# A change to a kernel

A Trainium2 kernel in raw Bass. Each change is traced through the code before it is run; then its result is given, and at the end why.

## The inputs

From the reference program:

~~~python
kernel_name = 'mk_prb_d1_jaxref_r8_d2275f'
_drawn_inputs = setup_inputs
def setup_inputs(seed: int=0):
    np.random.seed(seed)
    _w = jnp.asarray
    def _L0_attn_setup():
        import jax, jax.numpy as jnp
        import numpy as np
        B, S, E, H = (2, 256, 128, 8)
        DH = E // H
        F = DH // 2
        key = jax.random.key(seed)
        ks = jax.random.split(key, 7)
        sc = E ** (-0.5)
        return {'x': jax.random.normal(ks[0], (B, S, E), dtype=jnp.float32), 'Wq': jax.random.normal(ks[1], (E, E), dtype=jnp.float32) * sc, 'Wk': jax.random.normal(ks[2], (E, E), dtype=jnp.float32) * sc, 'Wv': jax.random.normal(ks[3], (E, E), dtype=jnp.float32) * sc, 'norm_w': jnp.ones((H, DH), dtype=jnp.float32), 'Wo': jax.random.normal(ks[4], (E, E), dtype=jnp.float32) * sc, 'bo': jnp.zeros((E,), dtype=jnp.float32), 'diff_weight': jnp.float32(0.2)}
    _L0_attn_in = _L0_attn_setup()
    def _L0_ffn_setup():
        import jax, jax.numpy as jnp
        import numpy as np
        D_MODEL, FF_DIM = (128, 256)
        N_SHARED, N_ROUTED, TOP_K = (1, 8, 2)
        BATCH, SEQ = (2, 256)
        key = jax.random.key(seed)
        ks = jax.random.split(key, 8)
        init = lambda k, shape: jax.random.normal(k, shape, jnp.float32) * 0.02
        x = jax.random.normal(ks[0], (BATCH, SEQ, D_MODEL), jnp.float32)
        Wg = init(ks[1], (D_MODEL, N_ROUTED))
        Ws1 = init(ks[2], (D_MODEL, FF_DIM))
        Ws3 = init(ks[3], (D_MODEL, FF_DIM))
        Ws2 = init(ks[4], (FF_DIM, D_MODEL))
        We1 = init(ks[5], (N_ROUTED, D_MODEL, FF_DIM))
        We3 = init(ks[6], (N_ROUTED, D_MODEL, FF_DIM))
        We2 = init(ks[7], (N_ROUTED, FF_DIM, D_MODEL))
        return {'x': x, 'Wg': Wg, 'Ws1': Ws1, 'Ws3': Ws3, 'Ws2': Ws2, 'We1': We1, 'We3': We3, 'We2': We2}
    _L0_ffn_in = _L0_ffn_setup()
    _d = {'L0_attn_x': _L0_attn_in['x'], 'L0_attn_Wq': _L0_attn_in['Wq'], 'L0_attn_Wk': _L0_attn_in['Wk'], 'L0_attn_Wv': _L0_attn_in['Wv'], 'L0_attn_norm_w': _L0_attn_in['norm_w'], 'L0_attn_Wo': _L0_attn_in['Wo'], 'L0_attn_bo': _L0_attn_in['bo'], 'L0_attn_diff_weight': _L0_attn_in['diff_weight'], 'L0_ffn_Wg': _L0_ffn_in['Wg'], 'L0_ffn_Ws1': _L0_ffn_in['Ws1'], 'L0_ffn_Ws3': _L0_ffn_in['Ws3'], 'L0_ffn_Ws2': _L0_ffn_in['Ws2'], 'L0_ffn_We1': _L0_ffn_in['We1'], 'L0_ffn_We3': _L0_ffn_in['We3'], 'L0_ffn_We2': _L0_ffn_in['We2']}
    _x0 = _d['L0_attn_x']
    _d['L0_attn_x'] = jax.random.normal(jax.random.fold_in(jax.random.key(seed), 1), (8, 512, 128), dtype=_x0.dtype)
    del _x0
    return _d
def setup_inputs(seed=0):
    import zlib
    import numpy as np
    out = dict(_drawn_inputs(seed))
    spreads = {'L0_attn_norm_w': (1.0, 0.2), 'L0_attn_bo': (0.0, 0.1)}
    factors = {'L0_ffn_Wg': 8.0,
     'L0_ffn_Ws1': 8.0,
     'L0_ffn_Ws3': 8.0,
     'L0_ffn_Ws2': 8.0,
     'L0_ffn_We1': 8.0,
     'L0_ffn_We3': 8.0,
     'L0_ffn_We2': 8.0}
    for name, (base, spread) in spreads.items():
        noise = np.random.default_rng([zlib.crc32(name.encode()), seed]).standard_normal(out[name].shape)
        drawn = base * np.exp(spread * noise) if base else spread * noise
        out[name] = jnp.asarray(drawn.astype(out[name].dtype))
    for name, factor in factors.items():
        out[name] = (out[name] * factor).astype(out[name].dtype)
    return out
~~~

## The kernel

This version passes the check below. Parts that the changes do not touch are left out, as marked.

~~~python
import concourse.bass as bass
from concourse import mybir
from contextlib import ExitStack
def differential_attention_moe_block(
    nc: bass.Bass,
    x_in: bass.AP,
    Wq: bass.AP,
    Wk: bass.AP,
    Wv: bass.AP,
    norm_w: bass.AP,
    Wo: bass.AP,
    bo: bass.AP,
# ... lines 13 to 21 left out
):
# ... lines 23 to 28 left out
    BATCH, SEQ, D = x_in.shape
    H, DH = norm_w.shape
    MAPS = 2
    FD = DH // MAPS
    HM = H * MAPS
    E = We1.shape[0]
    FF = We1.shape[2]
    TOPK, SHARED = 2, 1
    P = 128
    QT = SEQ // P
    PARTS = 3
    TERMS = PARTS * PARTS * FD
    ROWS = TERMS + PARTS
# ... lines 42 to 44 left out
    GROUPS = HM // 4
    TILES = HM * QT
    UNITS = HM * QT // 2
    VW = 32
    NP = 8
    NHB = 4
    FC = FF // P
    CH = (E + SHARED) * FC
    RCH = E * FC
# ... lines 54 to 59 stand in the diff
    m_scr = nc.dram_tensor("m_scr", (2, PARTS, HM, SEQ), bf16, kind="Internal").ap()
    w_scr = nc.dram_tensor("w_scr", (2, E * SEQ), f32, kind="Internal").ap()
    ctx = ExitStack()
    with ctx:
        def sb(name, shape, dt=f32):
            return ctx.enter_context(nc.sbuf_tensor(name, shape, dt))
# ... lines 66 to 70 left out
        ident_b = sb("ident_b", [P, P], bf16)
# ... lines 72 to 79 left out
        bos = sb("bos", [P, 1])
# ... lines 81 to 85 left out
        half = sb("half", [P, QT])
        one = sb("one", [P, 1])
        scrap = sb("scrap", [P, 1])
        rank = sb("rank", [P, QT, E])
        xin = sb("xin", [P, QT, D])
        xc = sb("xc", [P, QT, D])
        sq = sb("sq", [P, QT, D])
# ... lines 93 to 97 left out
        qparts = sb("qparts", [P, PARTS, SEQ], bf16)
        kparts = sb("kparts", [P, PARTS, SEQ], bf16)
        ones_b = sb("ones_b", [PARTS, SEQ], bf16)
        qop = [sb(f"qop{i}", [ROWS, HM, SEQ], bf16) for i in range(2)]
        kop = [sb(f"kop{i}", [ROWS, HM, SEQ], bf16) for i in range(2)]
        vop = [sb(f"vop{i}", [P, QT, H, VW]) for i in range(2)]
        rowmax = sb("rowmax", [P, HM, QT])
        mpad = sb("mpad", [P, QT, P], bf16)
        mparts = mpad[:, :, 0:PARTS * HM].rearrange("p t (a m) -> p t a m", a=PARTS)
        mres = sb("mres", [P, QT, 2, HM])
        mrows = sb("mrows", [PARTS * HM, SEQ], bf16)
# ... lines 109 to 125 left out
        qres = probs[:, NP - 2, :]
        kres = probs[:, NP - 1, :]
# ... lines 128 to 132 left out
        yT = nT
        res = sb("res", [P, QT, D])
        w_raw = res
        S = [pb(f"S{i}", [P, 2, SEQ]) for i in range(2)]
        ST = [pb(f"ST{i}", [P, SEQ]) for i in range(3)]
        O = pb("O", [P, SEQ])
        s_wraw, s_small, s_wbig = sem("w_raw_loaded"), sem("small_loaded"), sem("w_big_loaded")
        s_id, s_wT, s_wTc, s_const = sem("ident_set"), sem("wT_ready"), sem("wT_copied"), sem("const_steps")
        s_half, s_pad, s_v0, s_w13, s_kone = sem("half_set"), sem("pad_set"), sem("v_set"), sem("w13_split"), sem("k_ones_set")
# ... lines 142 to 144 left out
        s_q, s_k, s_v, s_g = sem("q_ready"), sem("k_ready"), sem("v_ready"), sem("g_ready")
        s_q1, s_k1, s_vc, s_z = sem("q1_ready"), sem("k1_ready"), sem("v_copied"), sem("z_copied")
        s_qr, s_kr, s_q3, s_k3 = sem("q_res"), sem("k_res"), sem("q_split"), sem("k_split")
        s_qst, s_kst, s_ql, s_kl = sem("q_stored"), sem("k_stored"), [sem("q_loaded0"), sem("q_loaded1")], [sem("k_loaded0"), sem("k_loaded1")]
        s_eg, s_tk, s_rwT, s_rwc = sem("gate_exp"), sem("top_steps"), sem("rwT_ready"), sem("rwT_copied")
        s_rws, s_rwb = sem("rw_stored"), [sem(f"rw_loaded{n}") for n in range(NRW)]
        s_s, s_mx, s_ms, s_mT, s_mc = sem("s_ready"), sem("max_ready"), sem("max_split"), sem("mT_ready"), sem("m_copied")
        s_mst, s_ml = sem("m_stored"), sem("m_loaded")
        s_st, s_p, s_av, s_oe = sem("st_ready"), sem("probs_ready"), sem("av_done"), sem("o_copied")
        s_ot, s_on, s_nT, s_nc = sem("oT_ready"), sem("o_steps"), sem("nT_ready"), sem("nT_copied")
        s_h1, s_h3, s_si, s_hm, s_hw = sem("h1_ready"), sem("h3_ready"), sem("silu_ready"), sem("hid_ready"), sem("hidw_ready")
        s_y, s_wo, s_yc, s_u = sem("down_done"), sem("y_ready"), sem("y_copied"), sem("u_ready")
        s_rs, s_rp = sem("ln_pow"), sem("rms_pow")
        s_rank, s_warm, s_ones = sem("rank_set"), sem("table_warm"), sem("ones_set")
        s_hh, s_hl = sem("hh_ready"), sem("hl_ready")
        s_xr, s_out, s_ost = sem("xres_loaded"), sem("res_ready"), sem("out_stored")
        block = ctx.enter_context(nc.Block())
        def batches(eng, attend, ffn):
            attend(0, 0, more=True, behind=False)
            with eng.Fori(0, BATCH // 2 - 1) as i:
                for par in range(2):
                    ffn(2 * i + par, par, more=True, prep=True)
                    attend(2 * i + par + 1, 1 - par, more=True, behind=True)
            ffn(BATCH - 2, 0, more=True, prep=False)
            attend(BATCH - 1, 1, more=False, behind=True)
            ffn(BATCH - 1, 1, more=False, prep=False)
        @block.sync
        def _(sp):
            sp.dma_start(xin[:, :, :], x_in[0].rearrange("(t p) d -> p t d", p=P)).then_inc(s_xin, 16)
            for j, w in enumerate((Wq, Wk, Wv, Wo)):
                sp.dma_start(w_raw[:, j, :], w).then_inc(s_wraw, 16)
            sp.dma_start(nw_col[:, :], norm_w.rearrange("h (e o) -> (h e) o", o=1)).then_inc(s_small, 16)
            sp.dma_start(bo_col[:, :], bo.rearrange("(d o) -> d o", o=1)).then_inc(s_small, 16)
            sp.dma_start(dw_col[:, :], diff_weight.partition_broadcast(P)).then_inc(s_small, 16)
            sp.dma_start(wg[:, :], Wg).then_inc(s_small, 16)
            sp.dma_start(w2[:, 0, :, :], Ws2.rearrange("(c f) d -> f c d", f=P)).then_inc(s_wbig, 16)
            for c in range(FC):
                sp.dma_start(w2[:, 1:, c, :], We2[:, c * P:(c + 1) * P, :].rearrange("e f d -> f e d"))\
                  .then_inc(s_wbig, 16)
            def load_x(x):
                sp.wait_ge(s_ln, LN_STEPS * (x - 1) + 3)
                sp.dma_start(xin[:, :, :], x_in[x].rearrange("(t p) d -> p t d", p=P)).then_inc(s_xin, 16)
            def lay_qk(x, par):
                sp.wait_ge(s_q3, 3 * x + 3)
                sp.dma_start(q_scr[par].rearrange("a p t -> p a t"), qparts[:, :, :]).then_inc(s_qst, 16)
                sp.wait_ge(s_k3, 3 * x + 3)
                sp.dma_start(k_scr[par, 0:PARTS].rearrange("a p t -> p a t"), kparts[:, :, :]).then_inc(s_kst, 16)
                sp.dma_start(k_scr[par, PARTS:].rearrange("a p t -> p a t"), kparts[:, 0:PARTS - 1, :])\
                  .then_inc(s_kst, 16)
                R = PARTS * FD
                sp.wait_ge(s_qst, 16 * x + 16)
                for r in range(PARTS):
                    sp.dma_start(qop[par][r * R:(r + 1) * R, :, :],
                                 q_scr[par].rearrange("a (f m) t -> (a f) m t", m=HM)).then_inc(s_ql[par], 16)
                sp.wait_ge(s_kst, 32 * x + 32)
                for r in range(PARTS):
# ... lines 201 to 211 stand in the diff
            def load_rw(x, par):
                sp.wait_ge(s_rws, 16 * x + 16)
                sp.wait_ge(s_hw, RCH * x)
                for e in range(NRW):
                    sp.dma_start(rwb[:, e, :], w_scr[par, e * SEQ:(e + 1) * SEQ].partition_broadcast(P))\
                      .then_inc(s_rwb[e], 16)
            def load_res(b):
                sp.dma_start(res[:, :, :], x_in[b].rearrange("(t p) d -> p t d", p=P)).then_inc(s_xr, 16)
            load_x(1)
            sp.wait_ge(s_ones, 1)
            for i in range(2):
                sp.dma_start(kop[i][TERMS:ROWS, :, :], ones_b[:, :].unsqueeze(1).to_broadcast([PARTS, HM, SEQ]))\
# ... lines 224 to 232 stand in the diff
                sp.wait_ge(s_out, b + 1)
                sp.dma_start(out[b].rearrange("(t p) d -> p t d", p=P), res[:, :, :]).then_inc(s_ost, 16)
            def attend(b, par, more, behind):
                if behind:
                    store_out(b - 1)
                    sp.wait_ge(s_ost, 16 * b)
                    load_res(b)
            def ffn(b, par, more, prep):
                if prep:
# ... lines 242 to 248 stand in the diff
                if more:
                    load_rw(b + 1, 1 - par)
            batches(sp, attend, ffn)
            store_out(BATCH - 1)
            sp.wait_ge(s_ost, 16 * BATCH)
        @block.gpsimd
        def _(gp):
            nc.gpsimd.memset(half[:, :], -0.5).then_inc(s_half, 1)
            nc.gpsimd.memset(one[:, :], 1.0).then_inc(s_half, 1)
            nc.gpsimd.memset(ident[:, :], 0.0).then_inc(s_id, 1)
            nc.gpsimd.memset(ident_b[:, :], 0.0).then_inc(s_id, 1)
            gp.wait_ge(s_id, 2)
            for m in (ident, ident_b):
                nc.gpsimd.affine_select(out=m[:, :], in_=m[:, :], compare_op=ALU.not_equal, fill=1.0, base=0,
                                        pattern=[[-1, P]], channel_multiplier=1).then_inc(s_id, 1)
            def split(x, n, s_res, s_parts, parts, r):
                if n == 0:
                    gp.wait_ge(s_res, x + 1)
                    nc.gpsimd.tensor_tensor(parts[:, 1, :], r, ones, ALU.mult).then_inc(s_parts, 1)
# ... lines 268 to 270 left out
                if n == 2:
                    gp.wait_ge(s_parts, 3 * x + 2)
                    nc.gpsimd.tensor_tensor(parts[:, 2, :], r, ones, ALU.mult).then_inc(s_parts, 1)
            def split_q(x, n):
                split(x, n, s_qr, s_q3, qparts, qres)
            def split_k(x, n):
                split(x, n, s_kr, s_k3, kparts, kres)
            def split_x(x, par):
                gp.wait_ge(s_xTc, x + 1)
                nc.gpsimd.tensor_tensor(xh[par][:, :], xT[:, :], ones, ALU.mult).then_inc(s_xs, 1)
# ... lines 281 to 289 left out
            def norm_pow(x):
                gp.wait_ge(s_ln, LN_STEPS * x + 6)
                nc.gpsimd.tensor_tensor(ln_s[:, 4, :], ln_s[:, 3, :], half[:, :], ALU.pow).then_inc(s_rs, 1)
            def rms_pow(b):
                gp.wait_ge(s_on, OE_STEPS * b + 4 * QT + 3)
                nc.gpsimd.tensor_tensor(o_st[:, 0, :], o_st[:, 1, :], half[:, :], ALU.pow).then_inc(s_rp, 1)
# ... lines 296 to 303 left out
            nc.gpsimd.memset(mpad[:, :, :], 0.0).then_inc(s_pad, 1)
# ... lines 305 to 332 left out
            def ffn(b, par, more, prep):
                for c in range(CH):
# ... lines 335 to 338 left out
                    if c >= SHARED * FC:
# ... lines 340 to 342 left out
                        gp.wait_ge(s_hm, CH * b + c + 1)
                        nc.gpsimd.tensor_tensor(hid[:, c % NHB, :], hid[:, c % NHB, :], rwb[:, e % NRW, :],
                                                ALU.mult).then_inc(s_hw, 1)
# ... lines 346 to 349 left out
                if prep:
                    gp.wait_ge(s_h3, CH * (b + 1))
# ... lines 352 to 354 left out
        def _(act):
            def copy_xT(x):
                act.wait_ge(s_xT, x + 1)
                if x is not 0:
                    act.wait_ge(s_xs, 2 * x)
                    act.wait_ge(s_g, x)
                nc.scalar.activation(xT[:, :], ST[1][:, :], ACT.Copy).then_inc(s_xTc, 1)
            def copy_q(x):
                act.wait_ge(s_q, x + 1)
                if x is not 0:
                    act.wait_ge(s_qst, 16 * x)
                nc.scalar.activation(qparts[:, 0, :], ST[2][:, :], ACT.Copy).then_inc(s_q1, 1)
            def copy_k(x):
                act.wait_ge(s_k, x + 1)
                if x is not 0:
                    act.wait_ge(s_kst, 32 * x)
                nc.scalar.activation(kparts[:, 0, :], ST[0][:, :], ACT.Copy).then_inc(s_k1, 1)
            def copy_v(x, par):
                act.wait_ge(s_v, x + 1)
                nc.scalar.activation(vop[par][:, :, :, 0:DH],
                                     ST[1][:, :].rearrange("p (t h e) -> p t h e", t=QT, h=H),
                                     ACT.Copy).then_inc(s_vc, 1)
            def copy_z(x, bank):
                act.wait_ge(s_g, x + 1)
                nc.scalar.activation(zg[:, :, :].rearrange("p t e -> p (t e)"), ST[bank][:, 0:QT * E], ACT.Copy)\
                   .then_inc(s_z, 1)
            def gate_exp(x):
                act.wait_ge(s_z, x + 1)
                act.wait_ge(s_tk, TOP_STEPS * x)
                nc.scalar.activation(eg[:, :, :], zg[:, :, :], ACT.Exp, scale=-1.0).then_inc(s_eg, 1)
            def copy_rwT(x, bank=0):
# ... lines 386 to 395 stand in the diff
                nc.scalar.activation(wqkvT[:, j, :].rearrange("p (f m) -> p m f", m=HM),
                                     ST[0][:, j * P:(j + 1) * P].rearrange("p (m f) -> p m f", m=HM),
                                     ACT.Copy).then_inc(s_wTc, 1)
            nc.scalar.activation(wqkvT[:, 2, :], ST[0][:, 2 * P:3 * P], ACT.Copy).then_inc(s_wTc, 1)
            copy_xT(0)
# ... lines 401 to 403 left out
            copy_v(0, 0)
            copy_z(0, 2)
            gate_exp(0)
            copy_xT(1)
            copy_q(1)
# ... lines 409 to 432 stand in the diff
            def round_hid(b, c):
                if c < SHARED * FC:
                    act.wait_ge(s_hm, CH * b + c + 1)
                else:
                    act.wait_ge(s_hw, RCH * b + c - SHARED * FC + 1)
                if c >= 2:
                    act.wait_ge(s_y, CH * b + c - 1)
                nc.scalar.activation(hh[:, c % 2, :], hid[:, c % NHB, :], ACT.Copy).then_inc(s_hh, 1)
            def load_rw(b, par, e):
                act.wait_ge(s_hw, RCH * b + (e - NRW + 1) * FC)
                act.dma_start(rwb[:, e % NRW, :], w_scr[par, e * SEQ:(e + 1) * SEQ].partition_broadcast(P))\
                   .then_inc(s_rwb[e % NRW], 16)
            def ffn(b, par, more, prep):
                for c in range(CH):
                    if c >= 2:
                        round_hid(b, c - 2)
                    act.wait_ge(s_h1, CH * b + c + 1)
                    if c >= 2:
                        act.wait_ge(s_hm, CH * b + c - 1)
                    nc.scalar.activation(sil[:, c % 2, :], S[c % 2][:, 0, :], ACT.Silu).then_inc(s_si, 1)
                    e = c // 2 - SHARED + 2
                    if c % 2 == 0 and NRW <= e < E:
                        load_rw(b, par, e)
# ... lines 456 to 462 stand in the diff
                        if c == 6:
                            copy_q(b + 2)
                        if c == 7:
                            copy_k(b + 2)
                        if c == 9:
                            copy_v(b + 2, par)
                        if c == 11:
                            copy_z(b + 2, 1)
                    if c == 15:
                        act.wait_ge(s_nT, b + 1)
# ... lines 473 to 481 stand in the diff
            V = nc.vector
            def step(ins, s, n):
                ins.then_inc(s, 1)
                dve.wait_ge(s, n)
            def per_tile(col, width):
                return col.unsqueeze(2).to_broadcast([P, col.shape[1], width])
            def chained(makes, s, at, waits):
                def link(n, make):
                    def run():
                        if n:
                            dve.wait_ge(s, at + n)
                        if n in waits:
                            waits[n]()
                        make().then_inc(s, 1)
                    return run
                return [link(n, make) for n, make in enumerate(makes)]
            def norm_steps(x, first=False):
                def loaded():
                    dve.wait_ge(s_xin, 16 * x + 16)
                def free():
                    if not first:
# ... lines 503 to 505 left out
                return chained([
                    lambda: V.reduce_sum(ln_s[:, 0, :], xin[:, :, :], AX),
                    lambda: V.tensor_scalar(ln_s[:, 1, :], ln_s[:, 0, :], -1.0 / D, None, ALU.mult),
                    lambda: V.tensor_tensor(xc[:, :, :], xin[:, :, :], per_tile(ln_s[:, 1, :], D), ALU.add),
                    lambda: V.tensor_tensor(sq[:, :, :], xc[:, :, :], xc[:, :, :], ALU.mult),
                    lambda: V.reduce_sum(ln_s[:, 2, :], sq[:, :, :], AX),
                    lambda: V.tensor_scalar(ln_s[:, 3, :], ln_s[:, 2, :], 1.0 / D, LN_EPS, ALU.mult, ALU.add),
                    lambda: V.tensor_tensor(xn[:, :, :], xc[:, :, :], per_tile(ln_s[:, 4, :], D), ALU.mult),
                ], s_ln, LN_STEPS * x, {0: loaded, 2: free, 6: rooted})
            def residue(x, s_first, s_done, s_parts, parts, r, bank):
                dve.wait_ge(s_first, x + 1)
                if x is not 0:
                    dve.wait_ge(s_parts, 3 * x)
                V.tensor_tensor(r, ST[bank][:, :], parts[:, 0, :], ALU.subtract).then_inc(s_done, 1)
            def top_steps(x):
                at = TOP_STEPS * x
                T = [tk[:, n, :, :] for n in range(9)]
                C = [tks[:, n, :] for n in range(8)]
                def st(n, make):
                    def run():
                        if n == 1:
                            dve.wait_ge(s_eg, x + 1)
                        else:
                            dve.wait_ge(s_tk, at + n - 1)
                        if n == TOP_STEPS and x is not 0:
                            dve.wait_ge(s_rwT, x)
                        make().then_inc(s_tk, 1)
                    return run
                tt, ts = V.tensor_tensor, V.tensor_scalar
                gate, eq, cand, hot1, rest, hot2, hot, kept = T[0], T[1], T[2], T[3], T[4], T[5], T[6], T[7]
                makes = [
                    lambda: ts(T[8], eg[:, :, :], 1.0, None, ALU.add),
# ... lines 538 to 540 left out
                    lambda: tt(cand, eq, rank[:, :, :], ALU.mult),
                    lambda: V.reduce_max(C[1], cand, AX),
                    lambda: tt(hot1, cand, per_tile(C[1], E), ALU.is_equal),
                    lambda: V.scalar_tensor_tensor(out=rest, in0=hot1, scalar=-2.0, in1=gate, op0=ALU.mult, op1=ALU.add),
                    lambda: V.reduce_max(C[2], rest, AX),
                    lambda: tt(eq, rest, per_tile(C[2], E), ALU.is_ge),
                    lambda: tt(cand, eq, rank[:, :, :], ALU.mult),
                    lambda: V.reduce_max(C[3], cand, AX),
                    lambda: tt(hot2, cand, per_tile(C[3], E), ALU.is_equal),
                    lambda: tt(hot, hot1, hot2, ALU.add),
                    lambda: tt(kept, hot, gate, ALU.mult),
                    lambda: tt(C[4], C[0], C[2], ALU.add),
                    lambda: ts(C[5], C[4], float(SHARED + TOPK), None, ALU.mult),
                    lambda: V.reciprocal(C[6], C[5]),
                    lambda: tt(rw[:, :, :], kept, per_tile(C[6], E), ALU.mult),
                ]
                return [st(n + 1, m) for n, m in enumerate(makes)]
# ... lines 558 to 576 stand in the diff
            dve.wait_ge(s_small, 64)
            step(V.tensor_scalar(omd[:, :], dw_col[:, :], -1.0, 1.0, ALU.mult, ALU.add), s_const, 1)
            step(V.tensor_scalar(ndw[:, :], dw_col[:, :], -1.0, None, ALU.mult), s_const, 2)
            step(V.tensor_tensor(wos[:, :], nw_col[:, :], omd[:, :], ALU.mult), s_const, 3)
            step(V.tensor_tensor(bos[:, :], bo_col[:, :], omd[:, :], ALU.mult), s_const, 4)
            dve.wait_ge(s_wTc, 3)
            V.tensor_scalar(woT[:, :], ST[0][:, 3 * P:4 * P], wos[:, 0:1], None, ALU.mult).then_inc(s_woT, 1)
            norm1 = norm_steps(1)
            for run in norm1[:3]:
                run()
            residue(0, s_q1, s_qr, s_q3, qparts, qres, 2)
            residue(0, s_k1, s_kr, s_k3, kparts, kres, 0)
            for n, part in ((1, 1), (3, 2)):
                dve.wait_ge(s_kr if n == 1 else s_k3, 1 if n == 1 else 2)
                V.tensor_copy(kparts[:, part, :], kres).then_inc(s_k3, 1)
                if n == 1:
                    dve.wait_ge(s_k3, 1)
# ... lines 594 to 611 stand in the diff
                V.tensor_tensor(res[:, :, :].rearrange("p t d -> p (t d)"), O[:, :],
                                res[:, :, :].rearrange("p t d -> p (t d)"), ALU.add).then_inc(s_out, 1)
            def attend(b, par, more, behind):
                if more:
                    top = top_steps(b + 1)
                    for u in range(UNITS):
                        row_max(b + 1, u)
                        if behind and u == 1:
                            residual(b - 1)
                        if 4 <= u < 4 + TOP_STEPS:
                            top[u - 4]()
                elif behind:
                    residual(b - 1)
            def unpack_o(b, t):
                o = ST[(2, 0)[t % 2]][:, :].rearrange("p (m c) -> p m c", m=HM)
                second = o_inv[:, :].rearrange("p (h i) -> p h i", i=MAPS)[:, :, 1:2]
                both = o_sc[:, :, :].rearrange("p (h i) e -> p h i e", i=MAPS)
                return [
                    lambda: V.reciprocal(o_inv[:, :].unsqueeze(2), o[:, :, DH:DH + 1]),
                    lambda: V.tensor_scalar(second, second, ndw[:, 0:1], None, ALU.mult),
                    lambda: V.tensor_tensor(o_sc[:, :, :], o[:, :, 0:DH], per_tile(o_inv[:, :], DH), ALU.mult),
                    lambda: V.tensor_tensor(o_n[:, t, :].rearrange("p (h e) -> p h e", h=H), both[:, :, 0, :],
                                            both[:, :, 1, :], ALU.add),
                ]
            def o_steps(b):
                def transposed(t):
                    return lambda: dve.wait_ge(s_ot, QT * b + t + 1)
                def rooted():
                    dve.wait_ge(s_rp, b + 1)
                waits = {4 * t: transposed(t) for t in range(QT)}
                waits[4 * QT + 3] = rooted
                return chained([make for t in range(QT) for make in unpack_o(b, t)] + [
                    lambda: V.tensor_tensor(sq[:, :, :], o_n[:, :, :], o_n[:, :, :], ALU.mult),
                    lambda: V.reduce_sum(o_st[:, 0, :], sq[:, :, :], AX),
                    lambda: V.tensor_scalar(o_st[:, 1, :], o_st[:, 0, :], 1.0 / D, RMS_EPS, ALU.mult, ALU.add),
                    lambda: V.tensor_tensor(o_n[:, :, :], o_n[:, :, :], per_tile(o_st[:, 0, :], D), ALU.mult),
# ... lines 648 to 654 left out
            def rest_hid(b, c):
                dve.wait_ge(s_hh, CH * b + c + 1)
                if c >= 2:
                    dve.wait_ge(s_y, CH * b + c - 1)
                V.tensor_tensor(hl[:, c % 2, :], hid[:, c % NHB, :], hh[:, c % 2, :].bitcast(f32), ALU.subtract)\
                 .then_inc(s_hl, 1)
            def ffn(b, par, more, prep):
# ... lines 662 to 668 stand in the diff
                    dve.wait_ge(s_si, CH * b + c + 1)
                    dve.wait_ge(s_h3, CH * b + c + 1)
                    V.tensor_tensor(hid[:, c % NHB, :], S[c % 2][:, 1, :], sil[:, c % 2, :], ALU.mult)\
                     .then_inc(s_hm, 1)
                    for chain, n in SIDE.get(c, ()):
                        if chain == "o":
                            o[n]()
                        elif prep:
                            norm[n]()
                    if prep and c == 7:
                        residue(b + 2, s_q1, s_qr, s_q3, qparts, qres, 2)
                    if prep and c == 8:
                        residue(b + 2, s_k1, s_kr, s_k3, kparts, kres, 0)
                rest_hid(b, CH - 2)
                rest_hid(b, CH - 1)
# ... lines 684 to 686 left out
        def _(pe):
            mm, tr = nc.tensor.matmul, nc.tensor.transpose
            def tiles_T(dst, src, idn, s):
                for t in range(QT):
                    last = tr(dst[:, t * P:(t + 1) * P], src(t), idn)
                last.then_inc(s, 1)
            def do_xT(x, bank):
                pe.wait_ge(s_ln, LN_STEPS * x + LN_STEPS)
                tiles_T(ST[bank][:, :], lambda t: xn[:, t, :], ident[:, :], s_xT)
            def project(x, j, bank, s):
                pe.wait_ge(s_xTc, x + 1)
                mm(ST[bank][:, :], wqkvT[:, j, :], xT[:, :], start=True, stop=True).then_inc(s, 1)
            def do_v(x, bank):
                for t in range(QT):
                    last = mm(ST[bank][:, t * P:(t + 1) * P], xT[:, t * P:(t + 1) * P], wqkvT[:, 2, :],
                              start=True, stop=True)
                last.then_inc(s_v, 1)
            def do_g(x, bank):
                for t in range(QT):
                    last = mm(ST[bank][:, t * E:(t + 1) * E], xT[:, t * P:(t + 1) * P], wg[:, :],
                              start=True, stop=True)
                last.then_inc(s_g, 1)
# ... lines 709 to 719 stand in the diff
                         kop[par][0:TERMS, u // 2, :], start=True, stop=True)
                if half == 1:
                    ins.then_inc(s_s, 1)
            pe.wait_ge(s_id, 4)
            pe.wait_ge(s_wraw, 64)
            for j in range(4):
                last = tr(ST[0][:, j * P:(j + 1) * P], w_raw[:, j, :], ident[:, :])
            last.then_inc(s_wT, 1)
            do_xT(0, 1)
            pe.wait_ge(s_wTc, 3)
            project(0, 0, 2, s_q)
            pe.wait_ge(s_woT, 1)
            project(0, 1, 0, s_k)
            do_v(0, 1)
# ... lines 734 to 792 stand in the diff
                            s = 4 * (quad - 1) + j
                            pe.wait_ge(s_p, TILES * b + s + 1)
                            mm(O[VW * j:VW * (j + 1), :], vop[par][:, t, (4 * g + j) // MAPS, :],
                               probs[:, s % NP, :], start=(t == 0), stop=(t == QT - 1),
                               tile_position=(0, VW * j)).then_inc(s_av, 1)
            def do_oT(b, t, bank):
                for g in range(GROUPS):
                    last = tr(ST[bank][:, g * P:(g + 1) * P], oT[:, g, t * P:(t + 1) * P], ident[:, :])
                last.then_inc(s_ot, 1)
            def down(b, c):
                pe.wait_ge(s_hl, CH * b + c + 1)
                wh, wl = w2h[:, c // FC, c % FC, :], w2l[:, c // FC, c % FC, :]
                mm(O[:, :], wh, hh[:, c % 2, :], start=(c == 0), stop=False)
                mm(O[:, :], wh, hl[:, c % 2, :], start=False, stop=False)
# ... lines 807 to 819 stand in the diff
                        at = slice(side * FF + c % FC * P, side * FF + c % FC * P + P)
                        dst = S[c % 2][:, side, :]
                        mm(dst, w13h[:, c // FC, at], xh[par][:, :], start=True, stop=False)
                        mm(dst, w13h[:, c // FC, at], xl[par][:, :], start=False, stop=False)
                        mm(dst, w13l[:, c // FC, at], xh[par][:, :], start=False, stop=True).then_inc(s, 1)
                    if c >= LAG:
                        down(b, c - LAG)
# ... lines 827 to 835 stand in the diff
                        do_oT(b, 1, 0)
# ... lines 837 to 843 stand in the diff
                            project(x, 0, 2, s_q)
                        if c == 7:
                            pe.wait_ge(s_on, OE_STEPS * b + 8)
                            project(x, 1, 0, s_k)
                        if c == 9:
                            do_v(x, 1)
                        if c == 11:
                            pe.wait_ge(s_vc, x + 1)
                            do_g(x, 1)
                    if c == 8:
                        pe.wait_ge(s_on, OE_STEPS * b + 4)
                        if prep:
                            pe.wait_ge(s_qr, b + 3)
                        do_oT(b, 2, 2)
                    if c == 10:
                        pe.wait_ge(s_on, OE_STEPS * b + 8)
                        if prep:
                            pe.wait_ge(s_kr, b + 3)
                        do_oT(b, 3, 0)
                    if c == 15:
# ... lines 864 to 869 stand in the diff
            batches(pe, attend, ffn)
            finish(BATCH - 1)
_INS = ['L0_attn_x', 'L0_attn_Wq', 'L0_attn_Wk', 'L0_attn_Wv', 'L0_attn_norm_w', 'L0_attn_Wo', 'L0_attn_bo',
        'L0_attn_diff_weight', 'L0_ffn_Wg', 'L0_ffn_Ws1', 'L0_ffn_Ws3', 'L0_ffn_Ws2', 'L0_ffn_We1', 'L0_ffn_We3',
        'L0_ffn_We2']
# ... lines 875 to 891 left out
~~~

## The check

Each version is built for the chip and then run in the instruction-level simulator with its race detector on. The run must end, and the outputs must be finite and agree with the reference within bounds. A version can fail by a data race, a semaphore race, a deadlock, NaN or inf, wrong values, a read of memory that it has not written, or a refusal by the build. The simulator fills memory that was never written with NaN and refuses most reads of bytes that still belong to an earlier tile. The race detector takes semaphore waits and drains, with what follows from them, as order. Queue order serves between TensorE's matmuls and transposes, except in the row-tile case below; on another engine it does not order a compute instruction's write after an earlier compute instruction's read, whatever the distance. It also counts as data races, when nothing orders them, two engines on one PSUM bank and 32-partition quadrant, reads included; two matmuls from different row tiles of one tiling mode into one bank and quadrant; and two Pool instructions in which different Q7 cores both read or both write the same 16 partitions, the cores being counted from each operand's start partition. A wait on an engine's compute instruction covers its earlier compute instructions. Most reads of SBUF or PSUM bytes last written under another tensor's name are refused, padding included.

## Change 1, to the kernel above

~~~diff
--- before.py
+++ after.py
@@ -54,6 +54,7 @@
     NRW = 4
     NWB = 2
     LAG = 3
+    EARLY = HM // 2
     LN_STEPS, TOP_STEPS, MS_STEPS, OE_STEPS = 7, 19, 5, 4 * QT + 4
     q_scr = nc.dram_tensor("q_scr", (2, PARTS, P, SEQ), bf16, kind="Internal").ap()
     k_scr = nc.dram_tensor("k_scr", (2, 2 * PARTS - 1, P, SEQ), bf16, kind="Internal").ap()
@@ -201,11 +202,11 @@
                     sp.dma_start(kop[par][r * R:(r + 1) * R, :, :],
                                  k_scr[par, r:r + PARTS].rearrange("a (f m) t -> (a f) m t", m=HM))\
                       .then_inc(s_kl[par], 16)
-            def lay_m(x, par):
-                sp.wait_ge(s_mc, x + 1)
+            def lay_m(n, par, m0=0, m1=HM):
+                sp.wait_ge(s_mc, n + 1)
                 sp.dma_start(m_scr[par].rearrange("a m t -> (a m) t"), mrows[:, :]).then_inc(s_mst, 16)
-                sp.wait_ge(s_mst, 16 * x + 16)
-                sp.dma_start(qop[par][TERMS:ROWS, :, :], m_scr[par]).then_inc(s_ml, 16)
+                sp.wait_ge(s_mst, 16 * n + 16)
+                sp.dma_start(qop[par][TERMS:ROWS, m0:m1, :], m_scr[par, :, m0:m1, :]).then_inc(s_ml, 16)
             def store_rw(x, par):
                 sp.wait_ge(s_rwc, x + 1)
                 sp.dma_start(w_scr[par].rearrange("(e t) -> e t", e=E), rwT[:, :]).then_inc(s_rws, 16)
@@ -224,9 +225,10 @@
                   .then_inc(s_kone, 16)
             lay_qk(0, 0)
             lay_qk(1, 1)
-            lay_m(0, 0)
             store_rw(0, 0)
             load_rw(0, 0)
+            lay_m(0, 0, 0, EARLY)
+            lay_m(1, 0, EARLY, HM)
             sp.wait_ge(s_wT, 1)
             load_res(0)
             def store_out(b):
@@ -242,7 +244,7 @@
                     load_x(b + 2)
                 if more:
                     store_rw(b + 1, 1 - par)
-                    lay_m(b + 1, 1 - par)
+                    lay_m(b + 2, 1 - par)
                 if prep:
                     sp.wait_ge(s_st, TILES * (b + 1))
                     lay_qk(b + 2, par)
@@ -386,10 +388,11 @@
                 act.wait_ge(s_rwT, x + 1)
                 act.wait_ge(s_rws, 16 * x)
                 nc.scalar.activation(rwT[:, :], ST[bank][0:E, :], ACT.Copy).then_inc(s_rwc, 1)
-            def copy_m(x, bank):
-                act.wait_ge(s_mT, x + 1)
-                act.wait_ge(s_mst, 16 * x)
-                nc.scalar.activation(mrows[:, :], ST[bank][0:PARTS * HM, 0:SEQ // 2].bitcast(bf16), ACT.Copy)\
+            def copy_m(n, bank, first=False):
+                act.wait_ge(s_mT, n + 1)
+                if not first:
+                    act.wait_ge(s_mst, 16 * n)
+                nc.scalar.activation(mrows[:, :], bank[0:PARTS * HM, 0:SEQ // 2].bitcast(bf16), ACT.Copy)\
                    .then_inc(s_mc, 1)
             act.wait_ge(s_wT, 1)
             for j in range(2):
@@ -409,24 +412,33 @@
             copy_k(1)
             copy_v(1, 1)
             copy_z(1, 2)
-            copy_m(0, 0)
             copy_rwT(0, 1)
+            copy_m(0, ST[0], first=True)
             def warm(func):
                 nc.scalar.activation(scrap[:, :], bos[:, 0:1], func).then_inc(s_warm, 1)
             def attend(b, par, more, behind):
                 if not behind:
                     act.wait_ge(s_w2s, 3)
                 for s in range(TILES):
+                    if behind and s < 2:
+                        act.wait_ge(s_hl, CH * b - 1 + s)
                     act.wait_ge(s_st, TILES * b + s + 1)
                     if s >= NP:
                         act.wait_ge(s_av, TILES * b + s - NP + 1)
                     nc.scalar.activation(probs[:, s % NP, :], ST[s % 3][:, :], ACT.Exp, scale=SCALE).then_inc(s_p, 1)
                     if more and s == 2:
                         gate_exp(b + 1)
-                    if s % 16 == 5 and s > 16:
+                    if behind and s == 1:
+                        copy_y(b - 1)
+                    if not behind and s == 3:
+                        copy_m(1, O)
+                    if s % 16 == 4 and s > 16:
                         copy_o(b, s // 16 - 1)
+                warm(ACT.Silu)
                 copy_o(b, GROUPS - 1)
-                warm(ACT.Silu)
+            def copy_y(b):
+                act.wait_ge(s_wo, b + 1)
+                nc.scalar.activation(yT[:, :], O[:, :], ACT.Identity, bias=bos[:, 0:1]).then_inc(s_yc, 1)
             def copy_o(b, g):
                 act.wait_ge(s_av, TILES * b + 16 * (g + 1))
                 nc.scalar.activation(oT[:, g, :], O[:, :], ACT.Copy).then_inc(s_oe, 1)
@@ -456,7 +468,7 @@
                     if more and c == 0:
                         copy_rwT(b + 1)
                     if more and c == 2:
-                        copy_m(b + 1, 1)
+                        copy_m(b + 2, ST[1])
                     if prep:
                         if c == 5:
                             copy_xT(b + 2)
@@ -473,9 +485,10 @@
                         nc.scalar.activation(nT[:, :], ST[2][:, :], ACT.Copy).then_inc(s_nc, 1)
                 round_hid(b, CH - 2)
                 round_hid(b, CH - 1)
-                warm(ACT.Exp)
-                act.wait_ge(s_wo, b + 1)
-                nc.scalar.activation(yT[:, :], O[:, :], ACT.Identity, bias=bos[:, 0:1]).then_inc(s_yc, 1)
+                if more:
+                    warm(ACT.Exp)
+                else:
+                    copy_y(b)
             batches(act, attend, ffn)
         @block.vector
         def _(dve):
@@ -558,19 +571,23 @@
             def row_max(x, u):
                 dve.wait_ge(s_s, UNITS * x + u + 1)
                 V.reduce_max(rowmax[:, u // 2, u % 2 * 2:u % 2 * 2 + 2], S[u % 2][:, :, :], AX).then_inc(s_mx, 1)
-            def split_max(x):
-                at = MS_STEPS * x
-                if x is 0:
-                    dve.wait_ge(s_pad, 1)
-                dve.wait_ge(s_mx, UNITS * (x + 1))
-                if x is not 0:
-                    dve.wait_ge(s_mT, x)
-                m = rowmax[:, :, :].rearrange("p m t -> p t m")
-                step(V.tensor_scalar(mparts[:, :, 0, :], m, -1.0, None, ALU.mult), s_ms, at + 1)
-                step(V.tensor_tensor(mres[:, :, 0, :], m, mparts[:, :, 0, :], ALU.add), s_ms, at + 2)
-                step(V.tensor_scalar(mparts[:, :, 1, :], mres[:, :, 0, :], -1.0, None, ALU.mult), s_ms, at + 3)
-                step(V.tensor_tensor(mres[:, :, 1, :], mres[:, :, 0, :], mparts[:, :, 1, :], ALU.add), s_ms, at + 4)
-                step(V.tensor_scalar(mparts[:, :, 2, :], mres[:, :, 1, :], -1.0, None, ALU.mult), s_ms, at + 5)
+            def split_max(n, x, m0=0, m1=HM, first=False):
+                def reduced():
+                    if first:
+                        dve.wait_ge(s_pad, 1)
+                    else:
+                        dve.wait_ge(s_mT, n)
+                    dve.wait_ge(s_mx, UNITS * x + 2 * m1)
+                m = rowmax[:, m0:m1, :].rearrange("p m t -> p t m")
+                part = [mparts[:, :, a, m0:m1] for a in range(PARTS)]
+                left = [mres[:, :, a, m0:m1] for a in range(PARTS - 1)]
+                return chained([
+                    lambda: V.tensor_scalar(part[0], m, -1.0, None, ALU.mult),
+                    lambda: V.tensor_tensor(left[0], m, part[0], ALU.add),
+                    lambda: V.tensor_scalar(part[1], left[0], -1.0, None, ALU.mult),
+                    lambda: V.tensor_tensor(left[1], left[0], part[1], ALU.add),
+                    lambda: V.tensor_scalar(part[2], left[1], -1.0, None, ALU.mult),
+                ], s_ms, MS_STEPS * n, {0: reduced})
             V.memset(ones_b[:, :], 1.0).then_inc(s_ones, 1)
             for run in norm_steps(0, first=True):
                 run()
@@ -594,18 +611,24 @@
                     V.tensor_tensor(kres, kres, kparts[:, 1, :], ALU.subtract).then_inc(s_k3, 1)
             for run in norm1[3:]:
                 run()
-            residue(1, s_q1, s_qr, s_q3, qparts, qres, 2)
-            residue(1, s_k1, s_kr, s_k3, kparts, kres, 0)
             for e in range(E):
                 last = V.memset(rank[:, :, e:e + 1], float(E - e))
             last.then_inc(s_rank, 1)
             dve.wait_ge(s_rank, 1)
             top = top_steps(0)
+            early = split_max(0, 0, 0, EARLY, first=True)
             for u in range(UNITS):
                 row_max(0, u)
                 if u < TOP_STEPS:
                     top[u]()
-            split_max(0)
+                if u == 5:
+                    residue(1, s_q1, s_qr, s_q3, qparts, qres, 2)
+                if u == 7:
+                    residue(1, s_k1, s_kr, s_k3, kparts, kres, 0)
+                if 0 <= u - 2 * EARLY - 2 < MS_STEPS:
+                    early[u - 2 * EARLY - 2]()
+            for run in split_max(1, 0, EARLY, HM):
+                run()
             def residual(b):
                 dve.wait_ge(s_u, b + 1)
                 dve.wait_ge(s_xr, 16 * b + 16)
@@ -662,7 +685,8 @@
                 norm = norm_steps(b + 2) if prep else None
                 o = o_steps(b)
                 if more:
-                    split_max(b + 1)
+                    for run in split_max(b + 2, b + 1):
+                        run()
                 for c in range(CH):
                     if c >= 2:
                         rest_hid(b, c - 2)
@@ -709,11 +733,11 @@
             def do_rwT(x, bank=0):
                 pe.wait_ge(s_tk, TOP_STEPS * x + TOP_STEPS)
                 tiles_T(ST[bank][0:E, :], lambda t: rw[:, t, :], ident[:, :], s_rwT)
-            def do_mT(x, bank):
-                pe.wait_ge(s_ms, MS_STEPS * x + MS_STEPS)
-                tiles_T(ST[bank][:, 0:SEQ // 2].bitcast(bf16), lambda t: mpad[:, t, :], ident_b[:, :], s_mT)
-            def score_unit(x, par, u, half):
-                if half == 0 and u >= 2:
+            def do_mT(n, bank):
+                pe.wait_ge(s_ms, MS_STEPS * n + MS_STEPS)
+                tiles_T(bank[:, 0:SEQ // 2].bitcast(bf16), lambda t: mpad[:, t, :], ident_b[:, :], s_mT)
+            def score_unit(x, par, u, half, first=False):
+                if half == 0 and (u >= 2 or not first):
                     pe.wait_ge(s_mx, UNITS * x + u - 1)
                 t = u % 2 * 2 + half
                 ins = mm(S[u % 2][:, half, :], qop[par][0:TERMS, u // 2, t * P:(t + 1) * P],
@@ -734,59 +758,77 @@
             pe.wait_ge(s_small, 64)
             pe.wait_ge(s_qr, 1)
             do_g(0, 2)
-            pe.wait_ge(s_vc, 1)
-            do_xT(1, 1)
-            pe.wait_ge(s_z, 1)
-            project(1, 0, 2, s_q)
-            pe.wait_ge(s_kr, 1)
-            project(1, 1, 0, s_k)
-            do_v(1, 1)
-            pe.wait_ge(s_qr, 2)
-            do_g(1, 2)
             pe.wait_ge(s_ql[0], 48)
             pe.wait_ge(s_kl[0], 48)
             for u in range(UNITS):
                 for half in range(2):
-                    score_unit(0, 0, u, half)
-            pe.wait_ge(s_kr, 2)
-            do_mT(0, 0)
-            pe.wait_ge(s_vc, 2)
-            do_rwT(0, 1)
+                    score_unit(0, 0, u, half, first=True)
+                if u == 1:
+                    pe.wait_ge(s_vc, 1)
+                    do_xT(1, 1)
+                if u == 3:
+                    pe.wait_ge(s_z, 1)
+                    project(1, 0, 2, s_q)
+                if u == 5:
+                    pe.wait_ge(s_kr, 1)
+                    project(1, 1, 0, s_k)
+                if u == 7:
+                    do_v(1, 1)
+                if u == 9:
+                    pe.wait_ge(s_qr, 2)
+                    do_g(1, 2)
+                if u == TOP_STEPS + 2:
+                    pe.wait_ge(s_vc, 2)
+                    do_rwT(0, 1)
+                if u == 2 * EARLY + MS_STEPS + 3:
+                    pe.wait_ge(s_kr, 2)
+                    do_mT(0, ST[0])
             def finish(b):
                 pe.wait_ge(s_yc, b + 1)
                 tiles_T(O[:, :], lambda t: yT[:, t * P:(t + 1) * P], ident[:, :], s_u)
+            def score_tile(b, par, s, more):
+                if s == 0:
+                    pe.wait_ge(s_rwc, b + 1)
+                if s == 0 and more:
+                    pe.wait_ge(s_vc, b + 2)
+                    pe.wait_ge(s_z, b + 2)
+                if s >= 3:
+                    pe.wait_ge(s_p, TILES * b + s - 2)
+                m, t = s // (4 * QT) * 4 + s % 4, s // 4 % QT
+                mm(ST[s % 3][:, :], kop[par][:, m, t * P:(t + 1) * P], qop[par][:, m, :],
+                   start=True, stop=True).then_inc(s_st, 1)
+                if more:
+                    score_unit(b + 1, 1 - par, s // 2, s % 2)
+            def start_attend(b, par, more, behind, s):
+                if s == 0:
+                    pe.wait_ge(s_kone, 32)
+                    pe.wait_ge(s_ml, 16 * b + (32 if behind else 16))
+                    if more:
+                        pe.wait_ge(s_ql[1 - par], 24 * (b + par) + 48)
+                        pe.wait_ge(s_kl[1 - par], 24 * (b + par) + 48)
+                score_tile(b, par, s, more)
             def attend(b, par, more, behind):
+                pe.wait_ge(s_vc, b + 1)
                 if not behind:
-                    pe.wait_ge(s_kone, 32)
-                pe.wait_ge(s_ml, 16 * b + 16)
-                pe.wait_ge(s_vc, b + 1)
-                if more:
-                    pe.wait_ge(s_ql[1 - par], 24 * (b + par) + 48)
-                    pe.wait_ge(s_kl[1 - par], 24 * (b + par) + 48)
+                    for s in range(3):
+                        start_attend(b, par, more, behind, s)
                 for quad in range(GROUPS * QT + 1):
                     if quad < GROUPS * QT:
-                        g, t = divmod(quad, QT)
-                        for j in range(4):
-                            s = 4 * quad + j
-                            if s == 0:
-                                pe.wait_ge(s_mc, b + 1)
-                                pe.wait_ge(s_rwc, b + 1)
-                                if more:
-                                    pe.wait_ge(s_vc, b + 2)
-                                    pe.wait_ge(s_z, b + 2)
+                        for s in range(4 * quad, 4 * quad + 4):
+                            if not behind and s == EARLY * QT:
+                                pe.wait_ge(s_ml, 32)
                             if s >= 3:
-                                pe.wait_ge(s_p, TILES * b + s - 2)
-                            m = 4 * g + j
-                            mm(ST[s % 3][:, :], kop[par][:, m, t * P:(t + 1) * P], qop[par][:, m, :],
-                               start=True, stop=True).then_inc(s_st, 1)
-                            if more:
-                                score_unit(b + 1, 1 - par, 2 * quad + j // 2, j % 2)
+                                score_tile(b, par, s, more)
+                    if quad == 0 and not behind:
+                        do_mT(1, O)
                     if quad == 0 and behind:
                         finish(b - 1)
                     if quad:
                         g, t = divmod(quad - 1, QT)
                         if quad == 1 and behind:
                             pe.wait_ge(s_out, b)
+                        if quad == 1 and not behind:
+                            pe.wait_ge(s_mc, 2)
                         if t == 0 and g:
                             pe.wait_ge(s_oe, GROUPS * b + g)
                         for j in range(4):
@@ -807,13 +849,12 @@
                 mm(O[:, :], wl, hh[:, c % 2, :], start=False, stop=False).then_inc(s_y, 1)
             def ffn(b, par, more, prep):
                 pe.wait_ge(s_p, TILES * (b + 1))
-                pe.wait_ge(s_oe, GROUPS * (b + 1))
                 pe.wait_ge(s_xs, 2 * b + 2)
-                if more:
-                    pe.wait_ge(s_mx, UNITS * (b + 2))
                 pe.wait_ge(s_w13, 2 * (E + SHARED))
                 pe.wait_ge(s_w2s, 3)
                 for c in range(CH):
+                    if more and c < 2:
+                        pe.wait_ge(s_mx, UNITS * (b + 2) - 1 + c)
                     if c >= 2:
                         pe.wait_ge(s_hm, CH * b + c - 1)
                     for side, s in ((0, s_h1), (1, s_h3)):
@@ -827,9 +868,10 @@
                     if more and c == 0:
                         do_rwT(b + 1)
                     if c == 1:
+                        pe.wait_ge(s_oe, GROUPS * (b + 1))
                         do_oT(b, 0, 2)
                     if more and c == 2:
-                        do_mT(b + 1, 1)
+                        do_mT(b + 2, ST[1])
                     if c == 3:
                         if more:
                             pe.wait_ge(s_rwc, b + 2)
@@ -837,7 +879,7 @@
                     if prep:
                         x = b + 2
                         if c == 5:
-                            pe.wait_ge(s_mc, b + 2)
+                            pe.wait_ge(s_mc, b + 3)
                             do_xT(x, 1)
                         if c == 6:
                             pe.wait_ge(s_on, OE_STEPS * b + 4)
@@ -864,6 +906,14 @@
                         pe.wait_ge(s_on, OE_STEPS * (b + 1))
                         tiles_T(ST[2][:, :], lambda t: o_n[:, t, :], ident[:, :], s_nT)
                 for c in range(CH - LAG, CH):
+                    if more:
+                        s = c - CH + LAG
+                        if s < 2 and prep:
+                            pe.wait_ge(s_hm, CH * (b + 1) - 1)
+                        if s == 2:
+                            pe.wait_ge(s_nc, b + 1)
+                            pe.wait_ge(s_hm, CH * (b + 1))
+                        start_attend(b + 1, 1 - par, prep, True, s)
                     down(b, c)
                 pe.wait_ge(s_nc, b + 1)
                 mm(O[:, :], woT[:, :], nT[:, :], start=False, stop=True).then_inc(s_wo, 1)
~~~

### Trace

1. Hunks in order.
 - Constants: `EARLY` = 8. Others in numbers: HM 16, QT 4, TILES 64, UNITS 32, CH 18, TERMS 72, ROWS 75.
 - SP: `lay_m(n, par, m0, m1)` takes a head range. The prologue does store_rw, load_rw, then two lay_m; ffn uses n = b+2.
 - ACT: `copy_m` takes a bank and O joins the banks. Attend gains s_hl waits for s<2, `copy_y` at s==1, `copy_m(1, O)` at s==3, and copy_o at 20/36/52.
 - DVE: `split_max` becomes a chain over heads; residues of x=1 and the early split move into the unit loop.
 - PE: x=1 projections, rwT and mT go among the score units. Tiles 0 to 2 of b+1 move into ffn's tail. The s_oe and s_mx waits move; s_mc counts shift by one.

2. Prologue order, PE against DVE. Unit u>=2 waits s_mx >= u-1. After u=3 PE waits s_z 1 and projects q into ST[2]. DVE reaches `if u == 5: residue(1, s_q1...)` after row_max 5, which needs units 4 and 5 (s_mx 3, 4), so it is reachable. That residue waits s_q1 2, given by copy_q(1) after the projection. PE meanwhile does u=5, waits s_kr 1 and projects k; units 6 and 7 want s_mx 5 and 6, both given before the DVE stall. Residue k at u=7 follows the same pattern. `pe.wait_ge(s_qr, 2)` at u=9 follows the DVE's u=5. No cycle appears. How the left-out Pool lines order their splits is not printed.

3. Does the early split finish before PE needs it? It runs at u=18..22 and wants s_mx >= 16, i.e. heads 0..7 reduced. PE's do_rwT at u=21 wants s_tk 19 (DVE u=18). do_mT(0) at u=24 wants s_ms 5 (DVE u=22). PE unit 24 itself wants s_mx 23, which DVE can supply. ACT order is copy_rwT then copy_m, the same as PE's. Closed.

4. mpad contents at n=0: heads 8..15 hold the Pool memset's zeros. DVE waits `s_pad` in `reduced`, and PE waits s_ms after that, so the whole transpose reads written bytes. Split 1 overwrites heads 8..15 only after s_mT 1. rowmax is read in links 0 and 1, and later s_ms waits cover them before row_max(1, 0) writes.

5. DRAM m_scr[0]: lay_m(1) stores all 48 rows while lay_m(0)'s load may still be reading heads 0..7. SP has no s_ml wait, and the Trainium skill says two DMAs on one queue are not ordered (DMA page). Is this a race? SP's store waits s_mc 2, from `copy_m(1, O)`, which waits s_mT 2, from `do_mT(1, O)`, which PE issues after start_attend's `wait_ge(s_ml, 16)`. The load had landed by then. Ordered.

6. qop[0] rows 72..74: tile s uses head s//16*4 + s%4, so s<32 uses heads 0..7 and s=32 is head 8, the place of `s_ml, 32`. The second load writes heads 8..15, disjoint from the reads. s_ml 16 can be met only by the first load, since SP issues the second only after s_mc 2, which follows PE's own s_ml 16 wait.

7. O at the start: do_mT(1) writes O[:, 0:256] as 512 bf16, which is 1 KiB and fits. ACT reads it at s==3 after exp 3. PE's first AV write waits `s_mc, 2`. PE tile s=7 wants s_p 5, i.e. exp 4 after copy_m; copy_m wants s_mT 2, already issued in quad 0. No cycle or conflict. ST[0] for tile 0: s_ml 16 implies s_mc 1. ST[1] has s_rwc 1 and ST[2] has s_z 2.

8. Counts later. For b=0, split_max(2, 1) waits s_mT 2 and s_mx 64; do_mT(2) waits s_ms 15; copy_m(2) waits s_mst 32; lay_m(2) waits s_mc 3 and s_mst 48; attend(1) waits s_ml 48 = 16+32. c==5 waits s_mc b+3. At b=6: s_ml 144 for attend(7), from loads n=0..8, nine times 16. Agree.

9. The tail start, PSUM. Tile 0 takes ST[0], last read by the o steps for t=3; c==15 waited OE_STEPS*(b+1). Tile 1 takes ST[1]: s_z b+3 when preparing, otherwise s_mc through s_ml. Tile 2 takes ST[2]: `s_nc, b+1`. Score unit 0 takes S[0], last read by c=16, whose product is s_hm 18b+17 = CH*(b+1)-1. Unit 1 takes S[1], c=17, s_hm 18(b+1). All are covered.

10. Tail deadlock? Tile 0 precedes down(15). s_hm 18 needs rest_hid(15), which wants s_y 18b+14, given by down(13) in the loop. Rest_hid(17) wants down(15), issued after tile 0; down(17) wants that. ACT finishes round_hid(17) before attend. The q/k loads of b+2 depend on copies at c=6, 7 and on SP, whose earlier items (lay_m at c=2) are done. PE has issued every hidden c by then, so Pool's s_h3 wait can be met too. Parity: start_attend(b+1, 1-par, prep, True) matches the following attend in all seven cases, attend(1) to attend(7).

11. Exps 0 and 1 can now run before the last downs; exp 2 stands behind `copy_y`, which waits s_wo. Exps 0 to 2 write probs slots 0, 1, 2; hid may alias probs (that line is left out). ACT waits s_hl CH*b-1 and CH*b, the ends of hid 16 (slot 0) and 17 (slot 1). Each rest_hid waits s_hh, so the ACT and Pool reads are covered. Exp 3 and later need s_st 4, issued after every down. The printed lines leave no gap, though the aliases of hh and hl are unseen.

12. copy_y at s==1 waits s_wo; PE's tail does not need exp 1. Tile 3 wants s_p 1, finish wants s_yc, tile 5 wants exp 2. DVE's residual at u==1 needs unit 1 (tile 3), then s_u; PE reaches finish before tile 4. yT aliases nT, and s_wo closes PE's read of it.

13. copy_o at s=20 wants av 16, issued in quad 4; PE's tile 23 wants s_p 21, which is exp 20 before the copy. ffn: S[0] and S[1] are guarded by s_mx +31 and +32; s_oe is waited at c==1 before oT is read, and O is first overwritten by down(0) at c=3.

14. Every changed count balances and every moved wait has a replacement. The riskiest new access is the second store into m_scr[0] over the first load, closed by PE's `s_ml, 16` wait ahead of `do_mT(1, O)`. What remains is the unseen Pool order and the aliases. The forecast is a pass.

Verdict before the run: it passes the check (chance of passing: 80 in 100).

### Result

The version passed the check.

## Why change 1 passed

A near version failed with a data race:

~~~text
PsumBankConflict: PSUM bank conflict (core 0): PE WRITE(S0) and the earlier DVE READ(S0) both use PSUM bank 0, partitions 0-31, and nothing orders them: the earlier instruction is DVE instruction #90 and engine PE is only synchronized with DVE instructions through #89.
Prior Instruction I-2693 : DVE TensorReduce wait:S[s_ready]>=31 out=[dt.float32@rowmax_set+60:[[64, 128], [1, 2]]] in=[dt.float32@S0_set:[[1024, 128], [512, 2], [1, 512]]] op=AluOpType.max axis=AxisListType.X  update:S[max_ready]++1
[cut]
~~~

From that version to this one:

~~~diff
--- before.py
+++ after.py
@@ -737,6 +737,6 @@
                 pe.wait_ge(s_ms, MS_STEPS * n + MS_STEPS)
                 tiles_T(bank[:, 0:SEQ // 2].bitcast(bf16), lambda t: mpad[:, t, :], ident_b[:, :], s_mT)
-            def score_unit(x, par, u, half):
-                if half == 0 and u >= 2:
+            def score_unit(x, par, u, half, first=False):
+                if half == 0 and (u >= 2 or not first):
                     pe.wait_ge(s_mx, UNITS * x + u - 1)
                 t = u % 2 * 2 + half
@@ -763,5 +763,5 @@
             for u in range(UNITS):
                 for half in range(2):
-                    score_unit(0, 0, u, half)
+                    score_unit(0, 0, u, half, first=True)
                 if u == 1:
                     pe.wait_ge(s_vc, 1)
~~~

The tightest place is the start of `attend(0, 0, ...)`. `score_tile` for s=0 calls `score_unit(1, 1, 0, 0)`, which writes S[0] while DVE may still be in `row_max(0, 30)`, its last read of that bank.

In the earlier kernel PE issued `do_mT(0, 0)` first. Its `s_ms` 5 followed `dve.wait_ge(s_mx, UNITS * (x + 1))`, so all 32 row maxima were done. Now `s_ms` 5 ends the early split, which runs at u=18 to 22 and asks only `s_mx` 16. The `s_ml` 16 wait of `start_attend` therefore says nothing about units 30 and 31. PE's newest wait on the maxima is unit 31's, `s_mx` 30, which covers `row_max(0, 29)`.

The near version skipped the wait for every u below 2. Its message names PE WRITE(S0) against DVE #90, with `s_ready` >= 31 and output `rowmax_set+60`: that is `row_max(0, 30)`, and PE was synchronized only through #89. The PE unit is not printed, but it is likely `score_unit(1, 1, 0, 0)`.

Here `if half == 0 and (u >= 2 or not first)` makes units 0 and 1 of x=1 wait for `s_mx` 31 and 32. The rule, two engines on one PSUM bank and quadrant without order, comes from the message and the PSUM page.

On a chip. No chip run of this version is shown, and a pass in the simulator leaves that open.

The trace in hindsight. The forecast was right, but no step reached the place that decides it. Step 1 leaves out the changed condition in `score_unit`. Step 7 checks O and the three ST banks at the start of `attend(0, ...)`, not S[0] and S[1]. Step 9 checks S only for the tail start, where `s_hm` 18(b+1)-1 and 18(b+1) serve. Step 14's claim that moved waits are replaced was therefore not derived for this bank, though the code bears it out.



Steps 2 and 11 rested on left-out lines: the Pool order and the aliases of `hid`, `hh` and `hl`. The pass settles both doubts for the simulator's check only.

To carry over. When an early partial step replaces a full one ahead of a phase, list the PSUM banks which the phase's first writes reuse, and find for each a wait that covers the last read by the other engine; include first trips that a condition such as `u >= 2` exempts.
